# A change to a kernel

A Trainium2 kernel in raw Bass. Each change is traced through the code before it is run; then its result is given, and at the end why.

## The inputs

From the reference program:

~~~python
kernel_name = 'mk_adaln_attn_ffn_d1_seqx_r8_ba4d8b'
~~~

The reference program's inputs, by name, type and shape:

~~~text
x: float32 [8, 128, 512]
itok_B_0_23: int32 [8]
itok_B_4_50: int32 [8]
L0_cond_W: float32 [512, 512]
L0_cond_b: float32 [512]
L0_cond_lora_As: float32 [32, 512, 16]
L0_cond_lora_Bs: float32 [32, 16, 512]
L0_attn_scales_q: float32 [4, 4096]
L0_attn_scales_k: float32 [4, 1024]
L0_attn_scales_v: float32 [4, 1024]
L0_attn_scales_o: float32 [32, 512]
L0_attn_qw_q: int32 [512, 4096]
L0_attn_qw_k: int32 [512, 1024]
L0_attn_qw_v: int32 [512, 1024]
L0_attn_qw_o: int32 [4096, 512]
L0_cond2_A: float32 [64, 512, 16]
L0_cond2_B: float32 [64, 16, 512]
L0_ffn_gamma: float32 [512]
L0_ffn_beta: float32 [512]
L0_ffn_w1: float32 [512, 512]
L0_ffn_b1: float32 [512]
L0_ffn_w3: float32 [512, 512]
L0_ffn_b3: float32 [512]
~~~

## The kernel

This version passes the check below. Parts that the changes do not touch are left out, as marked.

~~~python
import concourse.bass as bass
from concourse import mybir
from contextlib import ExitStack
import numpy as np
F32 = mybir.dt.float32
F32R = mybir.dt.float32r
BF16 = mybir.dt.bfloat16
I32 = mybir.dt.int32
ALU = mybir.AluOpType
ACT = mybir.ActivationFunctionType
AX = mybir.AxisListType
P = 128
B = 8
D = 512
T = B * P
C = D // P
NH, NKV = 32, 8
REP = NH // NKV
R = 16
HALF = T // 2
HB = B // 2
ZERO = 8.0
SCALE = float(1.0 / np.sqrt(np.float32(P)))
MASKED = -3.0e38
MAGIC = 12582912.0
QMAX = 127.0
# ... lines 27 to 33 stand in the diff
    inv = (np.float32(1.0) / np.power(np.float32(10000.0), np.arange(0, P, 2, dtype=np.float32) / np.float32(P)))
    ang = (np.arange(P, dtype=np.float32)[None, :] * inv.astype(np.float32)[:, None]).astype(np.float32)
    t[:, K_COS:K_COS + P] = np.concatenate([np.cos(ang), np.cos(ang)], 0)
    t[:, K_SIN:K_SIN + P] = np.concatenate([-np.sin(ang), np.sin(ang)], 0)
    t[:, K_TRI:K_TRI + P] = np.where(np.arange(P)[:, None] >= np.arange(P)[None, :], 0.0, MASKED)
# ... lines 39 to 44 stand in the diff
    const_dram = nc.inline_tensor(shape_constants(), name="shape_constants").ap()
    ctx = ExitStack()
    with ctx:
        ctx.enter_context(nc.allow_non_contiguous_dma(reason="a bias of 512 values, one per partition"))
        def sb(name, shape, dt=F32):
            return ctx.enter_context(nc.sbuf_tensor(name, shape, dt))
        def sem(name):
            return ctx.enter_context(nc.semaphore(name))
        consts = sb("consts", [P, K_END])
        ident, ones = consts[:, K_ID:K_ID + P], consts[:, K_ONE:K_ONE + P]
# ... lines 55 to 63 stand in the diff
        ctx_hi = sb("ctx_hi", [P, 2, T], F32R)
        ctx_lo = sb("ctx_lo", [P, 2, T], F32R)
        wkv_i = sb("wkv_i", [P, 2, C, P], I32)
        wkv = sb("wkv", [P, 2, C, P], F32R)
# ... lines 68 to 72 left out
        kT = sb("kT", [P, T])
# ... lines 74 to 81 left out
        rope_s = sb("rope_s", [P, 2, HALF])
# ... lines 83 to 88 left out
        negmax = sb("negmax", [P, 2, HB])
        rowsum = sb("rowsum", [P, 2, HB])
        rowinv = sb("rowinv", [P, 2, HB])
# ... lines 92 to 94 left out
        ff_inv = sb("ff_inv", [P, 2, C])
# ... lines 96 to 99 left out
        WT = sb("WT", [P, C, D])
# ... lines 101 to 103 left out
        eight = [stage[:, b, :] for b in range(4)] + [raw_v[:, 0, :], raw_v[:, 1, :], v_flat[:, 0:D], v_flat[:, D:2 * D]]
        x_nat = eight
        W_nat = [raw_q[:, 0, :], raw_q[:, 1, :], raw_k[:, 0, :], raw_k[:, 1, :]]
        lA = qT[:, 0, 0:C * P].rearrange("p (c n) -> p c n", c=C)
# ... lines 108 to 114 stand in the diff
        sc_nat = rope_c[:, 0, :]
        so_nat = rope_c[0:NH, 1, :]
        low_h = kT[:, :]
        q_flat = qT[:, :, :].rearrange("p a (b i) -> p (a b) i", i=D)
        y_ln = eight
        resid = [q_flat[:, b, :] for b in range(4)] + [WT[:, b, :] for b in range(4)]
        y_tmp, y_h, y_g, y_out = (raw_q, raw_k), rope_c, rope_s, probsT
# ... lines 122 to 132 left out
        flow = [ctx.enter_context(nc.psum_tensor(f"flow{n}", [P, HALF], F32)) for n in range(2)]
        banks = [pair[n // 2][:, n % 2, :] for n in range(6)] + [flow[0][:, :], flow[1][:, :]]
        d_const, d_la, d_na, d_bias = sem("d_const"), sem("d_la"), sem("d_na"), sem("d_bias")
        d_w = [sem(f"d_w{n}") for n in range(C)]
        d_x = [sem(f"d_x{b}") for b in range(B)]
        d_tables = sem("d_tables")
        d_ids = sem("d_ids")
        d_sc, d_rows = sem("d_sc"), sem("d_rows")
        d_ff = [sem(f"d_ff{k}") for k in range(2 * C)]
        d_wk, d_wv, d_wq, d_wo = sem("d_wk"), sem("d_wv"), sem("d_wq"), [sem("d_wo0"), sem("d_wo1")]
        d_out = [sem("d_out0"), sem("d_out1")]
        consts_made, dve_own = sem("consts_made"), sem("dve_own")
        xT_done, xT_act, xT_dve = sem("xT_done"), sem("xT_act"), sem("xT_dve")
        WT_done, WT_act, WT_dve = sem("WT_done"), sem("WT_act"), sem("WT_dve")
# ... lines 147 to 152 stand in the diff
        early_proj, early_first, early_added = sem("early_proj"), sem("early_first"), sem("early_added")
        early_swap_q, early_swap_k = sem("early_swap_q"), sem("early_swap_k")
        early_cos, early_sin, early_scales = sem("early_cos"), sem("early_sin"), sem("early_scales")
        step_done, act_drained, dve_drained = sem("step_done"), sem("act_drained"), sem("dve_drained")
# ... lines 157 to 166 left out
        so_set, mask_made, table_set = sem("so_set"), sem("mask_made"), sem("table_set")
# ... lines 168 to 180 left out
        Q, K, V, O = "q", "k", "v", "o"
        PERIOD = [[(Q, 0), (O, 1), (Q, 1), (Q, 2), (Q, 3), (K, 0), (O, 2), (O, 3), (K, 1), (O, 0)],
                  [(Q, 0), (O, 1), (Q, 1), (Q, 2), (Q, 3), (K, 2), (O, 2), (O, 3), (K, 3), (O, 0)],
                  [(Q, 0), (O, 1), (Q, 1), (Q, 2), (Q, 3), (V, 0), (V, 1), (O, 2), (O, 3), (V, 2), (O, 0)],
                  [(Q, 0), (O, 1), (Q, 1), (Q, 2), (Q, 3), (V, 3), (O, 2), (O, 3), (O, 0)]]
        STEPS = [(h, s) for h in range(REP) for s in PERIOD[h]]
        SKIPPED = 3
        def present(h, s, first, last):
            if first and h == 0 and s[0] == O and s[1] > 0:
                return False
            return not (last and (s[0] in (K, V) or s[0] == Q and h >= 2))
# ... lines 192 to 221 left out
                return None
            return [(t[0] - REP, t[1]) for t in STEPS if pair_of(*t) == pair_of(h, s, last)][-1]
        STEPS_LOOP = steps_by(NKV - 1, REP - 1, (O, 0), False, True)
        DRAINS_LOOP = drains_by(NKV - 1, REP - 1, (O, 0), False, True)
# ... lines 226 to 231 stand in the diff
            body(0, True, False)
            with eng.Fori(1, NKV - 1) as g:
                body(g, False, False)
            body(NKV - 1, False, True)
        def wait(eng, s, n):
            if not isinstance(n, int) or n > 0:
                eng.wait_ge(s, n)
        half = [slice(0, HALF), slice(HALF, T)]
        def linear_bank(k):
            return banks[k]
        def raw(kind):
            return {K: raw_k, V: raw_v}.get(kind, raw_q)
        def early_home(kind, f):
            return raw_v[:, 1, :] if kind == Q and f else raw(kind)[:, f, :]
# ... lines 246 to 249 left out
        def seq(b):
            return slice(b * P, (b + 1) * P)
        def per_seq(ap):
            return ap.rearrange("p (b n) -> p b n", b=HB)
        def on_each_seq(table):
            return table.unsqueeze(1).broadcast_to([P, HB, P])
        block = ctx.enter_context(nc.Block())
        @block.sync
        def _(sp):
            for m, chosen in enumerate((ids_a, ids_b)):
                sp.dma_start(ids[0:1, m, :], chosen.unsqueeze(0)).then_inc(d_ids, 16)
# ... lines 261 to 269 stand in the diff
                wait(sp, wv_made, g)
                for j, (w, landed) in enumerate(((qw_k, d_wk), (qw_v, d_wv))):
                    sp.dma_start(wkv_i[:, j, :, :], w[:, bass.ds(g * P, P)].rearrange("(c p) n -> p c n", p=P)).then_inc(landed, 16)
            def load_q(g):
                wait(sp, wq_made, REP * g)
                sp.dma_start(wq_i[:, :, :], qw_q[:, bass.ds(g * REP * P, REP * P)].rearrange("(c p) n -> p c n", p=P)).then_inc(d_wq, 16)
            def load_output(g, h):
                m = REP * g + h
                wait(sp, wo_made, m - 1)
                sp.dma_start(wo_i[:, h % 2, :], qw_o[bass.ds(m * P, P), :]).then_inc(d_wo[h % 2], 16)
            load_kv(0)
            load_q(0)
            for b in range(B):
                ib = sp.value_load(ids[0:1, 1, b:b + 1], min_val=0, max_val=low_a.shape[0] - 1)
                sp.dma_start(nA[:, :, b * R:(b + 1) * R],
                             low_a[bass.ds(ib, 1), :, :].rearrange("a (c p) r -> p (a c) r", p=P)).then_inc(d_na, 16)
                sp.dma_start(nB[b * R:(b + 1) * R, :],
# ... lines 287 to 289 left out
            def swap_half(kind, u, f, *before):
                into, done = (swap_k, early_swap_k) if kind == K else (swap_q, early_swap_q)
                for w in before:
                    sp.wait_ge(*w)
                sp.wait_ge(early_added, 3 * u + 3)
                for a, b in ((0, P // 2), (P // 2, 0)):
                    sp.dma_start(into[a:a + P // 2, f, :], early_home(kind, f)[b:b + P // 2, :]).then_inc(done, 16)
            def swap(into, source, done):
                for a, b in ((0, P // 2), (P // 2, 0)):
                    sp.dma_start(into[a:a + P // 2, :, :], source[b:b + P // 2, :, :]).then_inc(done, 16)
            swap_half(K, 0, 0)
            swap_half(Q, 1, 0)
            swap_half(K, 2, 1, (early_swap_k, 32))
            swap_half(Q, 3, 1, (early_swap_q, 32))
            load_kv(1)
            for m, row in enumerate((gamma, beta, b1, b3)):
                sp.dma_start(rows[:, m, :], row.partition_broadcast(P)).then_inc(d_rows, 16)
            sp.wait_ge(early_sin, 4)
            sp.wait_ge(early_added, 15)
            swap(swap_q, raw_q, swapped_q)
            def body(g, first, last, loads=True):
                for h in range(REP):
# ... lines 312 to 316 left out
                    if present(h, (Q, 3), first, last):
                        sp.wait_ge(dve_drained, drains_by(g, h, (Q, 3), first, last))
                        wait(sp, q_sin, 2 * n + 2)
                        swap(swap_q, raw_q, swapped_q)
                    if h == 1 and not last:
                        if loads:
                            load_kv(g + 2)
                        sp.wait_ge(dve_drained, drains_by(g, h, (K, 3), first, last))
                        sp.wait_ge(k_roped, 2 * g + 2)
                        swap(swap_k, raw_k, swapped_k)
            body(0, True, False)
            with sp.Fori(1, NKV - 2) as g:
# ... lines 329 to 331 left out
            for b in range(B):
                sp.wait_ge(out_made, b + 1)
                sp.dma_start(out[b, :, :], y_out[:, b % 2, :]).then_inc(d_out[b % 2], 16)
            for s in d_out:
                sp.wait_ge(s, 16 * (B // 2))
        @block.gpsimd
        def _(pool):
            for c in range(C):
                pool.dma_start(W_nat[c], W[seq(c), :]).then_inc(d_w[c], 16)
# ... lines 341 to 345 left out
            pool.dma_start(bias_col[:, :], bias.rearrange("(c p) -> p c", p=P)).then_inc(d_bias, 16)
# ... lines 347 to 353 left out
            def early_part(table, source, into, f, done):
                pool.tensor_tensor(per_seq(into[:, f, :]), per_seq(source), on_each_seq(table), ALU.mult).then_inc(done, 1)
            def early_add(count, f, target, parts, done):
                pool.wait_ge(early_cos, count)
                pool.wait_ge(early_sin, count)
                pool.tensor_tensor(target[:, half[f]], parts[0][:, f, :], parts[1][:, f, :], ALU.add).then_inc(done, 1)
            for f in range(2):
                pool.wait_ge(early_added, 6 * f + 3)
                pool.wait_ge(early_swap_k, 32 * f + 32)
                early_part(cos, raw_k[:, f, :], raw_k, f, early_cos)
# ... lines 364 to 375 stand in the diff
                for h in range(REP):
                    n = REP * g + h
                    ahead = not (last and h == 3)
                    def q_part(table, source, into, ready, done, f):
                        pool.wait_ge(*ready)
                        wait(pool, q_roped, 2 * n + f + 1)
                        pool.tensor_tensor(per_seq(into[:, f, :]), per_seq(source[:, f, :]), on_each_seq(table), ALU.mult).then_inc(done, 1)
                    def q_cosine(f):
                        ready = (early_added, 15) if first and h == 0 else (dve_drained, drains_by(g, h - 1, (Q, 3), first, last))
                        q_part(cos, raw_q, rope_c, ready, q_cos, f)
                    def q_sine(f):
                        q_part(sin, swap_q, rope_s, (swapped_q, 32 * n + 32), q_sin, f)
                    def q_add(f):
                        pool.wait_ge(q_cos, 2 * n + f + 1)
                        pool.wait_ge(q_sin, 2 * n + f + 1)
                        pool.tensor_tensor(qT[:, (h + 1) % 2, half[f]], rope_c[:, f, :], rope_s[:, f, :], ALU.add).then_inc(q_roped, 1)
                    def k_cosine(f):
                        pool.wait_ge(swapped_k, 32 * g + 32)
                        pool.tensor_tensor(per_seq(raw_k[:, f, :]), per_seq(raw_k[:, f, :]), on_each_seq(cos), ALU.mult).then_inc(k_cos, 1)
                    def k_sine(f):
                        pool.wait_ge(swapped_k, 32 * g + 32)
                        pool.tensor_tensor(per_seq(swap_k[:, f, :]), per_seq(swap_k[:, f, :]), on_each_seq(sin), ALU.mult).then_inc(k_sin, 1)
                    def k_add(f):
# ... lines 399 to 401 left out
                        pool.tensor_tensor(kT[:, half[f]], raw_k[:, f, :], swap_k[:, f, :], ALU.add).then_inc(k_roped, 1)
                    def normalise(f):
                        pool.wait_ge(inv_done, 2 * n + f + 1)
                        pr = per_seq(probs[:, 0, f, :])
                        pool.tensor_tensor(pr, pr, rowinv[:, f, :].unsqueeze(2).broadcast_to([P, HB, P]), ALU.mult).then_inc(probs_done, 1)
# ... lines 407 to 439 left out
            for i in range(B + 5):
                if 2 <= i < B + 2:
                    b = i - 2
                    pool.wait_ge(ff_scaled[0], b + 1)
                    pool.tensor_tensor(y_h[:, b % 2, :], y_h[:, b % 2, :], rows[:, 2, :], ALU.add).then_inc(b1_added, 1)
                if i < B:
                    pool.wait_ge(res_kept, i + 1)
                    pool.tensor_tensor(resid[i], resid[i], rows[:, 3, :], ALU.add).then_inc(res_half, 1)
                if i >= 5:
# ... lines 449 to 453 left out
                    pool.tensor_tensor(y_out[:, b % 2, :], probs[:, 0, b % 2, :], resid[b], ALU.add).then_inc(out_made, 1)
        @block.scalar
        def _(act):
            act.dma_start(consts[:, 0:P], const_dram[:, 0:P]).then_inc(d_const, 16)
            def load_x(f):
                for b in range(HB * f, HB * f + HB):
                    act.dma_start(x_nat[b], x[b, :, :]).then_inc(d_x[b], 16)
            load_x(0)
            act.dma_start(consts[:, P:K_END], const_dram[:, P:K_END]).then_inc(d_tables, 16)
            load_x(1)
            def load_ff(k):
                act.dma_start(w_nat[k], (w1, w3)[k // C][seq(k % C), :]).then_inc(d_ff[k], 16)
# ... lines 466 to 469 left out
            def keep_x(b, bank):
                act.wait_ge(xT_done, b + 1)
                act.activation(accT[:, :, seq(b)], bank.rearrange("p (c n) -> p c n", c=C), ACT.Copy).then_inc(xT_act, 1)
            for c in range(0, C, 2):
                keep_x(c, banks[c])
                act.wait_ge(WT_done, c + 1)
                act.activation(WT[:, :, seq(c)], banks[4 + c].rearrange("p (c n) -> p c n", c=C), ACT.Copy).then_inc(WT_act, 1)
            def keep_weights(k):
                m, oc = k // C, k % C
                act.wait_ge(ffT_done, k // 2 + 1)
                act.activation(ffT[:, m, :, oc * P:(oc + 2) * P].rearrange("p c (k n) -> p c k n", k=2),
                               banks[7 - k // 2 % 2].bitcast(BF16).rearrange("p (k c n) -> p c k n", k=2, c=C),
                               ACT.Copy).then_inc(ffT_kept, 1)
            def keep_upper(k):
                f, c = k // C, k % C
                act.wait_ge(lin_done, k + 1)
# ... lines 486 to 500 stand in the diff
                landed, made = ((d_wk, wk_made), (d_wv, wv_made))[j]
                act.wait_ge(landed, 16 * g + 16)
                dequant(wkv[:, j, :, :], wkv_i[:, j, :, :], made)
# ... lines 504 to 506 left out
            def early(kind, u, f, n=0):
                act.wait_ge(early_proj, 4 * u + 1)
                act.activation(early_home(kind, f), banks[0], ACT.Copy,
                               scale=sc_now[:, scale_slot(kind, n), 0:1]).then_inc(early_first, 1)
            def early_wide(kind, u, into, n=0):
                act.wait_ge(early_proj, 4 * u + 1)
                act.activation(flat(raw(kind)[:, :, :]), flat(into[:, :, :]), ACT.Copy,
                               scale=sc_now[:, scale_slot(kind, n), 0:1]).then_inc(early_first, 1)
            def exps(n, f, bank):
                act.wait_ge(negmax_done, 2 * n + f + 1)
                for b in range(HB):
# ... lines 518 to 534 stand in the diff
            early(K, 2, 1)
            early(Q, 3, 1)
            act.wait_ge(early_proj, 16)
            dequant_q(0, 2)
            act.wait_ge(lowT_done, 1)
            act.activation(low_bT[:, :, :], banks[7].rearrange("p (c n) -> p c n", c=C), ACT.Copy).then_inc(lowT_kept, 1)
            act.wait_ge(lowT_done, 2)
            act.activation(low_aT[:, :], banks[4], ACT.Copy).then_inc(lowT_kept, 1)
            act.wait_ge(early_cos, 2)
            act.wait_ge(early_swap_q, 32)
            early_wide(Q, 4, Q_PAIRS[0], n=1)
# ... lines 546 to 548 left out
            for f in range(2):
                act.wait_ge(vT_done, f + 1)
                act.activation(v_now[:, HB * f:HB * f + HB, :], per_seq(banks[4 + f]), ACT.Copy).then_inc(v_kept, 1)
            def body(g, first, last):
                for h in range(REP):
                    n = REP * g + h
                    def drain_first(kind, n):
                        act.wait_ge(step_done, steps_by(g, h, (kind, 0), first, last))
                        act.activation(flat(raw(kind)[:, :, :]), flat(pair[pair_of(h, (kind, 0), last)][:, :, :]), ACT.Copy,
                                       scale=sc_now[:, scale_slot(kind, h), 0:1]).then_inc(act_drained, 1)
                    def keep_turned(f):
                        act.wait_ge(probsT_done, 2 * n + f + 1)
                        act.activation(probsT[:, f, :], flow[f][:, :], ACT.Copy).then_inc(probsT_kept, 1)
                    def keep_values(turned, f):
                        act.wait_ge(vT_done, 2 * turned + f + 1)
                        act.activation(v_now[:, HB * f:HB * f + HB, :], per_seq(flow[f][:, :]), ACT.Copy).then_inc(v_kept, 1)
                    def keep_upper_context(f):
                        act.wait_ge(pv_done, 2 * n + f + 1)
                        act.activation(ctx_hi[:, h % 2, half[f]], flow[f][:, :], ACT.Copy).then_inc(ctx_kept, 1)
# ... lines 568 to 571 left out
                    if present(h, (Q, 0), first, last) and not (first and h == 0):
# ... lines 573 to 576 left out
                    if present(h, (Q, 0), first, last):
# ... lines 578 to 580 left out
                        drain_first(Q, n + 2)
# ... lines 582 to 604 left out
            for b in range(B):
                act.wait_ge(resT_done, b + 1)
                act.activation(resid[b], banks[b], ACT.Copy).then_inc(res_kept, 1)
            def keep_yT(m, b):
                act.wait_ge(yT_done[m], b + 1)
                act.activation(y_qT[:, m, b % 2, :, :],
                               banks[4 * m + b % 2][:, 0:C * P // 2].bitcast(BF16).rearrange("p (c n) -> p c n", c=C),
                               ACT.Copy).then_inc(yT_kept[m], 1)
            def round_rows(m, b, src):
# ... lines 614 to 616 left out
                act.activation(y_tmp[m][:, b % 2, :], src, ACT.Identity, bias=magic,
                               scale=y_inv[:, m, b:b + 1]).then_inc(rounded[m], 1)
            def take_magic(m, b):
# ... lines 620 to 622 left out
                act.activation(y_q[:, m, b % 2, :], y_tmp[m][:, b % 2, :], ACT.Copy, bias=-MAGIC).then_inc(yq_made[m], 1)
# ... lines 624 to 644 left out
        def _(dve):
            own = [0]
            def link(ins):
                own[0] += 1
                ins.then_inc(dve_own, 1)
# ... lines 650 to 666 stand in the diff
            for c in range(1, C, 2):
                keep_x(c, banks[c])
                dve.wait_ge(WT_done, c + 1)
                dve.tensor_copy(WT[:, :, seq(c)], banks[4 + c].rearrange("p (c n) -> p c n", c=C)).then_inc(WT_dve, 1)
            def keep_scales():
                dve.wait_ge(scT_done, 1)
                dve.tensor_scalar(sc_cols[:, 0:NH, :], banks[6][:, 0:P].rearrange("p (g h) -> p h g", g=C), SCALE, None, ALU.mult).then_inc(scT_kept, 1)
                for j in range(2):
                    a = P + C * NKV * j
                    dve.tensor_copy(sc_cols[:, NH + NKV * j:NH + NKV * (j + 1), :],
# ... lines 677 to 711 stand in the diff
                for j in range(1, C):
                    dve.wait_ge(early_proj, 4 * u + j + 1)
                    if j > 1:
                        dve.wait_ge(early_added, 3 * u + j - 1)
                    dve.scalar_tensor_tensor(out=into, in0=banks[j], scalar=sc_now[:, scale_slot(kind, n), j:j + 1], in1=into,
                                             op0=ALU.mult, op1=ALU.add).then_inc(early_added, 1)
            def early_wide(kind, u, pairs, n=0):
                into = flat(raw(kind)[:, :, :])
                dve.wait_ge(early_first, u + 1)
                for j in range(1, C):
# ... lines 722 to 724 left out
                    dve.scalar_tensor_tensor(out=into, in0=flat(pairs[j][:, :, :]), scalar=sc_now[:, scale_slot(kind, n), j:j + 1],
                                             in1=into, op0=ALU.mult, op1=ALU.add).then_inc(early_added, 1)
            def maxima(n, f, last_head=False):
                dve.wait_ge(scores_done, 2 * n + f + 1)
# ... lines 729 to 739 stand in the diff
            early_wide(Q, 4, Q_PAIRS, n=1)
            early_wide(V, 5, V_PAIRS)
            maxima(0, 1)
            def body(g, first, last):
                for h in range(REP):
                    n = REP * g + h
                    def inverse(f):
                        dve.wait_ge(exp_done, 2 * n + f + 1)
                        dve.reciprocal(rowinv[:, f, :], rowsum[:, f, :]).then_inc(inv_done, 1)
                    def drain(kind, j):
# ... lines 750 to 758 left out
                        dve.scalar_tensor_tensor(out=into, in0=flat(pair[pair_of(h, (kind, j), last)][:, :, :]),
                                                 scalar=sc_now[:, scale_slot(kind, h), j:j + 1], in1=into,
                                                 op0=ALU.mult, op1=ALU.add).then_inc(dve_drained, 1)
                    def add_output(c):
# ... lines 763 to 769 left out
                        a = accT[:, c, :]
                        dve.scalar_tensor_tensor(out=a, in0=flat(pair[pair_of(h, (O, c), last)][:, :, :]),
                                                 scalar=so_now[:, (h if c == 0 else h - 1) % 2, c:c + 1],
                                                 in1=a, op0=ALU.mult, op1=ALU.add).then_inc(dve_drained, 1)
                    def split_context(f):
                        dve.wait_ge(ctx_kept, 2 * n + f + 1)
                        dve.tensor_tensor(ctx_lo[:, h % 2, half[f]], flow[f][:, :], ctx_hi[:, h % 2, half[f]],
                                          ALU.subtract).then_inc(ctx_split, 1)
# ... lines 778 to 783 left out
                    for j in range(1, C):
                        drain(Q, j)
# ... lines 786 to 810 left out
            for i, c in enumerate(range(1, C)):
                dve.wait_ge(step_done, STEPS_LOOP + i + 1)
                dve.wait_ge(dve_drained, drains_by(NKV - 1, REP - 1, (O, c), False, True))
                a = accT[:, c, :]
                dve.scalar_tensor_tensor(out=a, in0=flat(pair[TAIL_PAIR[c]][:, :, :]), scalar=so_now[:, (NH - 1) % 2, c:c + 1],
                                         in1=a, op0=ALU.mult, op1=ALU.add).then_inc(dve_drained, 1)
            for f in range(2):
                dve.wait_ge(lowh_done, f + 1)
                dve.tensor_tensor(per_seq(low_h[:, half[f]]), per_seq(flow[f][:, :]),
                                  low_mask[:, HB * f:HB * f + HB].unsqueeze(2).broadcast_to([P, HB, P]),
                                  ALU.mult).then_inc(lowh_kept, 1)
            for b in range(B):
                dve.wait_ge(low_done, b + 1)
                ins = dve.bn_stats(stats[:, b, :], banks[b])
                if b == B - 1:
                    link(ins)
            for b in range(B):
                ins = dve.bn_aggr(moments[:, b, :], stats[:, b, :])
                if b == B - 1:
                    link(ins)
            link(dve.tensor_scalar(var[:, :], moments[:, :, 1], EPS, None, ALU.add))
            dve.tensor_scalar(rstd[:, 2, :], var[:, :], 0.5, None, ALU.mult).then_inc(var_done, 1)
            dve.wait_ge(std_done, 1)
            link(dve.reciprocal(rstd[:, 0, :], std[:, :]))
            link(dve.tensor_tensor(rstd[:, 1, :], rstd[:, 0, :], rstd[:, 0, :], ALU.mult))
            link(dve.tensor_tensor(rstd[:, 1, :], rstd[:, 1, :], rstd[:, 2, :], ALU.mult))
            link(dve.tensor_scalar(rstd[:, 1, :], rstd[:, 1, :], -1.0, 1.5, ALU.mult, ALU.add))
            link(dve.tensor_tensor(rstd[:, 0, :], rstd[:, 0, :], rstd[:, 1, :], ALU.mult))
            dve.wait_ge(d_rows, 64)
            for b in range(B):
                dve.scalar_tensor_tensor(out=y_ln[b], in0=banks[b], scalar=moments[:, b, 0:1], in1=rows[:, 0, :],
                                         op0=ALU.subtract, op1=ALU.mult).then_inc(ln_done, 1)
            def find_top(m, b, src):
                top = y_max[:, m, b:b + 1]
                link(dve.tensor_reduce(top, src, AX.X, ALU.max, apply_absolute_value=True))
                link(dve.tensor_scalar(y_scale[:, m, b:b + 1], top, 1.0 / QMAX, TINY, ALU.mult, ALU.max))
                dve.reciprocal(y_inv[:, m, b:b + 1], y_scale[:, m, b:b + 1]).then_inc(top_found[m], 1)
            def clip(m, b):
                dve.wait_ge(rounded[m], b + 1)
                t = y_tmp[m][:, b % 2, :]
                dve.tensor_scalar(t, t, MAGIC + QMAX, MAGIC - QMAX, ALU.min, ALU.max).then_inc(clipped[m], 1)
            def scale_product(m, b, out):
                dve.wait_ge(ff_done[m], b + 1)
                dve.scalar_tensor_tensor(out=out, in0=banks[4 * m + 2 + b % 2], scalar=y_scale[:, m, b:b + 1],
                                         in1=ff_row[:, m, :], op0=ALU.mult, op1=ALU.mult).then_inc(ff_scaled[m], 1)
            for i in range(B + 5):
# ... lines 857 to 861 left out
                if i < B:
                    dve.wait_ge(ln_done, i + 1)
                    link(dve.scalar_tensor_tensor(out=y_ln[i], in0=y_ln[i], scalar=rstd[:, 0, i:i + 1], in1=rows[:, 1, :],
                                                  op0=ALU.mult, op1=ALU.add))
# ... lines 866 to 879 left out
        def _(pe):
            pe.wait_ge(d_const, 16)
            def turn_x(b, bank):
                pe.wait_ge(d_x[b], 16)
# ... lines 884 to 893 stand in the diff
                for c in range(C):
                    mm = pe.transpose(banks[4 + o][:, seq(c)], W_nat[o][:, seq(c)], ident)
                mm.then_inc(WT_done, 1)
            def turn_scales():
# ... lines 898 to 904 left out
                for c in range(C):
                    a = P + 2 * C * NKV + NH * c
                    mm = pe.transpose(banks[6][:, a:a + NH], so_nat[:, seq(c)], ident[0:NH, 0:NH])
                mm.then_inc(scT_done, 1)
            def turn_weights(k):
                pe.wait_ge(ffq_made, k + 2)
                if k >= 4:
                    pe.wait_ge(ffT_kept, k // 2 - 1)
                bank = banks[7 - k // 2 % 2].bitcast(BF16)
                for i in range(2):
                    for c in range(C):
                        mm = pe.transpose(bank[:, (i * C + c) * P:(i * C + c + 1) * P], w_rounded[k + i][:, seq(c)], ident_b[:, :])
                mm.then_inc(ffT_done, 1)
            def linear(k):
# ... lines 919 to 928 stand in the diff
            pe.wait_ge(WT_dve, 2)
            linear(0)
            for b in range(HB, B):
                turn_x(b, banks[b])
            for k in range(1, C):
                linear(k)
            turn_scales()
            pe.wait_ge(xT_dve, 4)
# ... lines 937 to 950 stand in the diff
                        wait(pe, early_first, u)
                    else:
                        wait(pe, early_added, 3 * (u - 1) + j)
# ... lines 954 to 956 left out
                    pe.matmul(banks[j], w, h_hi[:, j, half[f]], start=True, stop=False)
                    pe.matmul(banks[j], w, h_lo[:, j, half[f]], start=False, stop=True).then_inc(early_proj, 1)
            def scores(f, par, bank):
                pe.matmul(bank, ident_b[:, :], on_each_seq(tri_b[:, :]), start=True, stop=False)
                for b in range(HB):
                    t = seq(HB * f + b)
                    mm = pe.matmul(bank[:, seq(b)], qT[:, par, t], kT[:, t], start=False, stop=(b == HB - 1))
                mm.then_inc(scores_done, 1)
            def turn_values(f, bank):
                for b in range(HB):
                    mm = pe.transpose(bank[:, seq(b)], raw_v[:, f, seq(b)], ident)
                mm.then_inc(vT_done, 1)
            def double_step(into, w, upper, lower):
                for f in range(2):
                    pe.matmul(into[:, f, :], w, upper[:, half[f]], start=True, stop=False)
                    mm = pe.matmul(into[:, f, :], w, lower[:, half[f]], start=False, stop=True)
                mm.then_inc(step_done, 1)
            def early_wide(kind, j, into):
                w = wkv[:, 1, j, :] if kind == V else wq[:, 1, j, :]
                for f in range(2):
                    pe.matmul(into[:, f, :], w, h_hi[:, j, half[f]], start=True, stop=False)
# ... lines 978 to 996 stand in the diff
                pe.matmul(banks[4 + m], ones, diag[:, m, :], start=True, stop=True).then_inc(ffrow_done, 1)
            pe.wait_ge(lo_made, 2 * C)
            early_project(K, 2, 1)
            early_project(Q, 3, 1)
# ... lines 1001 to 1004 left out
            for c in range(C):
                mm = pe.transpose(banks[7][:, seq(c)], nB[:, seq(c)], ident)
            mm.then_inc(lowT_done, 1)
            pe.wait_ge(ffrow_kept, 2)
            for c in range(C):
                mm = pe.transpose(banks[4][:, seq(c)], nA[:, c, :], ident)
            mm.then_inc(lowT_done, 1)
# ... lines 1012 to 1014 left out
            early_wide(Q, 0, Q_PAIRS[0])
            pe.wait_ge(early_added, 12)
            early_wide(Q, 1, Q_PAIRS[1])
            pe.wait_ge(lowT_kept, 2)
            early_wide(Q, 2, Q_PAIRS[2])
            pe.wait_ge(early_first, 5)
            early_wide(Q, 3, Q_PAIRS[3])
# ... lines 1022 to 1033 left out
            def body(g, first, last):
                for h in range(REP):
# ... lines 1036 to 1045 left out
                    def project(kind, j):
                        if not present(h, (kind, j), first, last):
                            return
                        if j == 0:
                            ready, count = {Q: (wq_made, n + 3), K: (wk_made, g + 2), V: (wv_made, g + 2)}[kind]
                            pe.wait_ge(ready, count)
                        w = {Q: wq[:, h % 2, j, :], K: wkv[:, 0, j, :], V: wkv[:, 1, j, :]}[kind]
                        free_pair(kind, j)
                        double_step(pair[pair_of(h, (kind, j), last)], w, h_hi[:, j, :], h_lo[:, j, :])
                    def output(c):
# ... lines 1056 to 1062 left out
                        double_step(pair[pair_of(h, (O, c), last)], wo[:, slot, seq(c)], ctx_hi[:, slot, :], ctx_lo[:, slot, :])
                    def turn_probs(f):
# ... lines 1065 to 1067 left out
                        for b in range(HB):
                            mm = pe.transpose(flow[f][:, seq(b)], probs[:, 0, f, seq(b)], ident)
                        mm.then_inc(probsT_done, 1)
                    def context(f):
# ... lines 1072 to 1074 left out
                        for b in range(HB):
                            mm = pe.matmul(flow[f][:, seq(b)], v_now[:, HB * f + b, :], probsT[:, f, seq(b)],
                                           start=(b == 0), stop=(b == HB - 1), skip_group_check=True)
                        mm.then_inc(pv_done, 1)
# ... lines 1079 to 1096 left out
                    project(Q, 0)
                    output(1)
                    project(Q, 1)
                    project(Q, 2)
                    if not last:
                        turn_probs(0)
                    project(Q, 3)
# ... lines 1104 to 1142 left out
            for c in range(1, C):
# ... lines 1144 to 1146 left out
                double_step(pair[TAIL_PAIR[c]], wo[:, slot, seq(c)], ctx_hi[:, slot, :], ctx_lo[:, slot, :])
            for c in range(C):
                pe.wait_ge(dve_drained, DRAINS_LOOP + c)
                for f in range(2):
                    mm = pe.matmul(flow[f][:, :], low_bT[:, c, :], accT[:, c, half[f]], start=(c == 0), stop=(c == C - 1))
                    if c == C - 1:
                        mm.then_inc(lowh_done, 1)
            pe.wait_ge(lowh_kept, 2)
            for b in range(B):
                pe.matmul(banks[b], low_h[:, seq(b)], low_aT[:, :], start=True, stop=True).then_inc(low_done, 1)
            for b in range(B):
                pe.wait_ge(ln_done, b + 1)
                for c in range(C):
                    mm = pe.transpose(banks[b][:, seq(c)], accT[:, c, seq(b)], ident)
                mm.then_inc(resT_done, 1)
            def turn_rows(m, b):
# ... lines 1163 to 1167 left out
                for c in range(C):
                    mm = pe.transpose(banks[4 * m + b % 2][:, c * P // 2:(c + 1) * P // 2].bitcast(BF16), y_q[:, m, b % 2, seq(c)], ident_b[:, :])
                mm.then_inc(yT_done[m], 1)
            def layer(m, b):
# ... lines 1172 to 1174 left out
                for c in range(C):
                    mm = pe.matmul(banks[4 * m + 2 + b % 2], y_qT[:, m, b % 2, c, :], ffT[:, m, c, :],
                                   start=(c == 0), stop=(c == C - 1))
                mm.then_inc(ff_done[m], 1)
# ... lines 1179 to 1191 left out
def kernel(**inputs):
# ... lines 1193 to 1196 left out
    for name in _INS:
        a = np.ascontiguousarray(inputs[name])
# ... lines 1199 to 1204 left out
~~~

## The check

Each version is built for the chip and then run in the instruction-level simulator with its race detector on. The run must end, and the outputs must be finite and agree with the reference within bounds. A version can fail by a data race, a semaphore race, a deadlock, NaN or inf, wrong values, a read of memory that it has not written, or a refusal by the build. The simulator fills memory that was never written with NaN and refuses most reads of bytes that still belong to an earlier tile.

## Change 1, to the kernel above

~~~diff
--- before.py
+++ after.py
@@ -27,7 +27,7 @@
 EPS = 1e-5
 TINY = 1e-8
 K_ID, K_COS, K_SIN, K_TRI, K_ONE, K_BLK = 0, P, 2 * P, 3 * P, 4 * P, 5 * P
-K_MAG, K_END = K_BLK + B, K_BLK + B + 1
+K_MAG, K_PAR, K_END = K_BLK + B, K_BLK + B + 1, K_BLK + B + 3
 def shape_constants():
     t = np.zeros((P, K_END), np.float32)
     t[:, K_ID:K_ID + P] = np.eye(P, dtype=np.float32)
@@ -39,6 +39,7 @@
     t[:, K_ONE:K_ONE + P] = 1.0
     t[:, K_BLK:K_BLK + B] = np.arange(P)[:, None] // R == np.arange(B)[None, :]
     t[:, K_MAG] = MAGIC
+    t[:, K_PAR:K_PAR + 2] = np.arange(P)[:, None] // R % 2 == np.arange(2)[None, :]
     return t
 def build(nc, x, ids_a, ids_b, W, bias, lora_a, lora_b, sc_q, sc_k, sc_v, sc_o, qw_q, qw_k, qw_v, qw_o,
           low_a, low_b, gamma, beta, w1, b1, w3, b3, out):
@@ -55,9 +56,10 @@
         cos, sin = consts[:, K_COS:K_COS + P], consts[:, K_SIN:K_SIN + P]
         low_mask = consts[:, K_BLK:K_BLK + B]
         magic = consts[:, K_MAG:K_MAG + 1]
+        parity = consts[:, K_PAR:K_PAR + 2]
         ident_b = sb("ident_b", [P, P], BF16)
         tri_b = sb("tri_b", [P, P], BF16)
-        lora_mask = sb("lora_mask", [P, B])
+        lora_parity = sb("lora_parity", [P, 2])
         accT = sb("accT", [P, C, T])
         h_hi = sb("h_hi", [P, C, T], F32R)
         h_lo = sb("h_lo", [P, C, T], F32R)
@@ -108,7 +110,7 @@
         lB = qT[:, 0, C * P:C * P + D]
         nA = qT[:, 1, 0:C * P].rearrange("p (c n) -> p c n", c=C)
         nB = qT[:, 1, C * P:C * P + D]
-        uT = kT[:, :]
+        uT = rope_s[:, 0, 0:2 * P]
         w_nat = [probs[:, i, j, :] for i in range(2) for j in range(2)] + [swap_q[:, 0, :], swap_q[:, 1, :], swap_k[:, 0, :], swap_k[:, 1, :]]
         w_rounded = [w_q[:, k, :] for k in range(4)] + [y_qT[:, m, k, :, :].rearrange("p c n -> p (c n)") for m in range(2) for k in range(2)]
         diag = probsT[:, :, :]
@@ -147,6 +149,7 @@
         scT_done, scT_kept = sem("scT_done"), sem("scT_kept")
         u_done, u_kept = sem("u_done"), sem("u_kept")
         lin_done, hi_made, lo_made = sem("lin_done"), sem("hi_made"), sem("lo_made")
+        ff_top, ff_rounded, ff_clipped = sem("ff_top"), sem("ff_rounded"), sem("ff_clipped")
         ffq_made, ffT_done, ffT_kept = sem("ffq_made"), sem("ffT_done"), sem("ffT_kept")
         diag_made, ffrow_done, ffrow_kept = sem("diag_made"), sem("ffrow_done"), sem("ffrow_kept")
         lowT_done, lowT_kept = sem("lowT_done"), sem("lowT_kept")
@@ -226,6 +229,11 @@
         Q_PAIRS = [pair[0], pair[1], pair[2], pair[0]]
         V_PAIRS = [pair[1], pair[2], pair[0], pair[1]]
         TAIL_PAIR = {1: 0, 2: 2, 3: 1}
+        STRIP = 2 * R
+        STRIPS = [slice(STRIP * q, STRIP * q + STRIP) for q in range(HB)]
+        def lora_place(b):
+            a = STRIP * (b % HB) + R * (b // HB)
+            return slice(a, a + R)
         def score_bank(f, last_head):
             return pair[2][:, f, :] if last_head else flow[f][:, :]
         def over_groups(eng, body):
@@ -261,9 +269,9 @@
             sp.wait_ge(d_ids, 32)
             for b in range(B):
                 ia = sp.value_load(ids[0:1, 0, b:b + 1], min_val=0, max_val=lora_a.shape[0] - 1)
-                sp.dma_start(lA[:, :, b * R:(b + 1) * R],
+                sp.dma_start(lA[:, :, lora_place(b)],
                              lora_a[bass.ds(ia, 1), :, :].rearrange("a (c p) r -> p (a c) r", p=P)).then_inc(d_la, 16)
-                sp.dma_start(lB[b * R:(b + 1) * R, :],
+                sp.dma_start(lB[lora_place(b), :],
                              lora_b[bass.ds(ia, 1), :, :].rearrange("a r o -> (a r) o")).then_inc(d_la, 16)
             def load_kv(g):
                 wait(sp, wk_made, g)
@@ -364,12 +372,10 @@
                 early_part(sin, swap_k[:, f, :], swap_k, f, early_sin)
                 pool.wait_ge(early_added, 6 * f + 6)
                 early_part(cos, early_home(Q, f), rope_c, f, early_cos)
-                pool.wait_ge(lin_done, C)
                 early_add(2 * f + 1, f, kT, (raw_k, swap_k), k_roped)
                 pool.wait_ge(early_swap_q, 32 * f + 32)
                 early_part(sin, swap_q[:, f, :], rope_s, f, early_sin)
-                pool.wait_ge(lin_done, 2 * C if f else C)
-                pool.wait_ge(u_done, 2)
+                pool.wait_ge(lin_done, 2 * C)
                 early_add(2 * f + 2, f, qT[:, 0, :], (rope_c, rope_s), q_roped)
             copy_scale(0, 2, q_scale_set)
             def body(g, first, last):
@@ -486,15 +492,20 @@
                 act.activation(h_hi[:, c, half[f]], linear_bank(k), ACT.Identity, bias=bias_col[:, c:c + 1]).then_inc(hi_made, 1)
             for k in range(C, 2 * C):
                 load_ff(k)
+            def round_weights(k):
+                m, c = k // C, k % C
+                act.wait_ge(ff_top, k + 1)
+                act.activation(w_nat[k], w_nat[k], ACT.Identity, bias=magic, scale=ff_inv[:, m, c:c + 1]).then_inc(ff_rounded, 1)
+            def take_weights(k):
+                act.wait_ge(ff_clipped, k + 1)
+                act.activation(w_rounded[k], w_nat[k], ACT.Copy, bias=-MAGIC).then_inc(ffq_made, 1)
             keep_x(4, banks[4])
             keep_x(6, banks[6])
-            keep_weights(0)
-            keep_weights(2)
-            keep_weights(4)
-            act.wait_ge(d_bias, 16)
-            for k in range(C):
-                keep_upper(k)
-            keep_weights(6)
+            act.wait_ge(d_tables, 16)
+            round_weights(0)
+            for k in range(4):
+                round_weights(k + 1)
+                take_weights(k)
             def dequant(dst, src, made):
                 act.activation(dst, src, ACT.Copy, bias=-ZERO).then_inc(made, 1)
             def dequant_kv(g, j):
@@ -518,17 +529,29 @@
                     e = act.activation(probs[:, 0, f, seq(b)], bank[:, seq(b)], ACT.Exp,
                                        bias=negmax[:, f, b:b + 1], accum_out=rowsum[:, f, b:b + 1])
                 e.then_inc(exp_done, 1)
+            keep_weights(0)
+            round_weights(5)
+            take_weights(4)
+            keep_weights(2)
+            act.wait_ge(d_bias, 16)
+            for k in range(C):
+                keep_upper(k)
+            round_weights(6)
+            take_weights(5)
             dequant_kv(0, 0)
             dequant_q(0, 0)
+            round_weights(7)
+            take_weights(6)
             act.wait_ge(early_scales, 3)
             early(K, 0, 0)
-            keep_upper(C)
-            early(Q, 1, 0)
-            keep_upper(C + 1)
+            take_weights(7)
+            keep_weights(4)
+            keep_weights(6)
             dequant_kv(0, 1)
             dequant_q(0, 1)
-            keep_upper(C + 2)
-            keep_upper(C + 3)
+            for k in range(C, 2 * C):
+                keep_upper(k)
+            early(Q, 1, 0)
             for m in range(2):
                 act.wait_ge(ffrow_done, m + 1)
                 act.activation(ff_row[:, m, :], banks[4 + m], ACT.Copy).then_inc(ffrow_kept, 1)
@@ -650,17 +673,17 @@
                 dve.wait_ge(dve_own, own[0])
             dve.wait_ge(d_const, 16)
             dve.tensor_copy(ident_b[:, :], ident).then_inc(consts_made, 1)
-            def quantise_weights(k):
+            def find_scale(k):
                 m, c = k // C, k % C
                 src, scale, inv = w_nat[k], ff_scale[:, m, c:c + 1], ff_inv[:, m, c:c + 1]
                 dve.wait_ge(d_ff[k], 16)
                 link(dve.tensor_reduce(inv, src, AX.X, ALU.max, apply_absolute_value=True))
                 link(dve.tensor_scalar(scale, inv, 1.0 / QMAX, TINY, ALU.mult, ALU.max))
-                link(dve.reciprocal(inv, scale))
-                link(dve.tensor_scalar(src, src, inv, MAGIC, ALU.mult, ALU.add))
-                link(dve.tensor_scalar(src, src, MAGIC + QMAX, MAGIC - QMAX, ALU.min, ALU.max))
-                dve.tensor_scalar(w_rounded[k], src, MAGIC, None, ALU.subtract).then_inc(ffq_made, 1)
+                dve.reciprocal(inv, scale).then_inc(ff_top, 1)
                 dve.tensor_scalar(diag[:, m, seq(c)], ident, scale, None, ALU.mult).then_inc(diag_made, 1)
+            def clip_weights(k):
+                dve.wait_ge(ff_rounded, k + 1)
+                dve.tensor_scalar(w_nat[k], w_nat[k], MAGIC + QMAX, MAGIC - QMAX, ALU.min, ALU.max).then_inc(ff_clipped, 1)
             def keep_x(b, bank):
                 dve.wait_ge(xT_done, b + 1)
                 dve.tensor_copy(accT[:, :, seq(b)], bank.rearrange("p (c n) -> p c n", c=C)).then_inc(xT_dve, 1)
@@ -677,35 +700,38 @@
                                     banks[6][:, a:a + C * NKV].rearrange("p (g h) -> p h g", g=C)).then_inc(scT_kept, 1)
                 a = P + 2 * C * NKV
                 dve.tensor_copy(so_cols[:, :, :], banks[6][:, a:a + C * NH].rearrange("p (c h) -> p h c", c=C)).then_inc(scT_kept, 1)
-            def keep_lora_rows(f):
-                dve.wait_ge(u_done, f + 1)
-                dve.tensor_tensor(per_seq(uT[:, half[f]]), per_seq(banks[4 + f]),
-                                  lora_mask[:, HB * f:HB * f + HB].unsqueeze(2).broadcast_to([P, HB, P]),
-                                  ALU.mult).then_inc(u_kept, 1)
+            def keep_lora_rows():
+                dve.wait_ge(u_done, HB)
+                dve.tensor_tensor(uT.rearrange("p (j n) -> p j n", j=2), banks[4][:, 0:2 * P].rearrange("p (j n) -> p j n", j=2),
+                                  lora_parity[:, :].unsqueeze(2).broadcast_to([P, 2, P]), ALU.mult).then_inc(u_kept, 1)
             def keep_rest(k):
                 f, c = k // C, k % C
                 dve.wait_ge(hi_made, k + 1)
                 dve.scalar_tensor_tensor(out=h_lo[:, c, half[f]], in0=linear_bank(k), scalar=bias_col[:, c:c + 1],
                                          in1=h_hi[:, c, half[f]], op0=ALU.add, op1=ALU.subtract).then_inc(lo_made, 1)
             dve.wait_ge(d_tables, 16)
-            dve.tensor_scalar(lora_mask[:, :], low_mask, 2.0, None, ALU.mult).then_inc(mask_made, 1)
+            dve.tensor_scalar(lora_parity[:, :], parity, 2.0, None, ALU.mult).then_inc(mask_made, 1)
             dve.tensor_copy(tri_b[:, :], consts[:, K_TRI:K_TRI + P]).then_inc(consts_made, 1)
             dve.wait_ge(mask_made, 1)
-            quantise_weights(0)
-            quantise_weights(1)
+            find_scale(0)
             keep_x(5, banks[5])
             keep_x(7, banks[7])
-            quantise_weights(2)
-            quantise_weights(3)
-            quantise_weights(4)
+            find_scale(1)
+            for k in range(2, 5):
+                clip_weights(k - 2)
+                find_scale(k)
+            clip_weights(3)
+            find_scale(5)
             keep_scales()
-            quantise_weights(5)
-            keep_lora_rows(0)
-            quantise_weights(6)
-            keep_lora_rows(1)
-            quantise_weights(7)
+            clip_weights(4)
+            keep_lora_rows()
+            find_scale(6)
+            clip_weights(5)
             for k in range(C):
                 keep_rest(k)
+            find_scale(7)
+            clip_weights(6)
+            clip_weights(7)
             def early_groups(kind, u, f, n=0):
                 into = early_home(kind, f)
                 dve.wait_ge(early_first, u + 1)
@@ -729,11 +755,9 @@
                 dve.tensor_reduce(negmax[:, f, :], per_seq(score_bank(f, last_head)), AX.X, ALU.max, negate=True).then_inc(negmax_done, 1)
             dve.wait_ge(early_scales, 3)
             early_groups(K, 0, 0)
-            keep_rest(C)
+            for k in range(C, 2 * C):
+                keep_rest(k)
             early_groups(Q, 1, 0)
-            keep_rest(C + 1)
-            keep_rest(C + 2)
-            keep_rest(C + 3)
             early_groups(K, 2, 1)
             early_groups(Q, 3, 1)
             maxima(0, 0)
@@ -884,10 +908,14 @@
                 for c in range(C):
                     mm = pe.transpose(bank[:, seq(c)], x_nat[b][:, seq(c)], ident)
                 mm.then_inc(xT_done, 1)
-            def lora_rows(f):
+            def lora_rows():
                 for c in range(C):
-                    mm = pe.matmul(banks[4 + f], lA[:, c, :], accT[:, c, half[f]], start=(c == 0), stop=(c == C - 1))
-                mm.then_inc(u_done, 1)
+                    tokens = accT[:, c, :].rearrange("p (j b n) -> p b j n", j=2, b=HB)
+                    for q in range(HB):
+                        mm = pe.matmul(banks[4][STRIPS[q], 0:2 * P].rearrange("p (j n) -> p j n", j=2), lA[:, c, STRIPS[q]],
+                                       tokens[:, q, :, :], start=(c == 0), stop=(c == C - 1), skip_group_check=True)
+                        if c == C - 1:
+                            mm.then_inc(u_done, 1)
             for o in range(C):
                 turn_x(o, banks[o])
                 pe.wait_ge(d_w[o], 16)
@@ -919,10 +947,15 @@
                 f, o = k // C, k % C
                 for c in range(C):
                     pe.matmul(linear_bank(k), WT[:, c, seq(o)], accT[:, c, half[f]], start=(c == 0), stop=False)
-            def linear_lora(k):
-                f, o = k // C, k % C
-                pe.wait_ge(u_kept, f + 1)
-                pe.matmul(linear_bank(k), lB[:, seq(o)], uT[:, half[f]], start=False, stop=True).then_inc(lin_done, 1)
+            def linear_lora(f):
+                pe.wait_ge(u_kept, 1)
+                for s in range(HB):
+                    for o in range(C):
+                        q = (o + s) % HB
+                        mm = pe.matmul(linear_bank(C * f + o)[:, seq(q)], lB[STRIPS[q], seq(o)], uT[STRIPS[q], seq(f)],
+                                       start=False, stop=(s == HB - 1), skip_group_check=True)
+                        if s == HB - 1:
+                            mm.then_inc(lin_done, 1)
             pe.wait_ge(xT_act, 2)
             pe.wait_ge(xT_dve, 2)
             pe.wait_ge(WT_act, 2)
@@ -937,14 +970,10 @@
             pe.wait_ge(consts_made, 2)
             turn_weights(0)
             pe.wait_ge(d_la, 16 * 2 * B)
-            lora_rows(0)
+            lora_rows()
             pe.wait_ge(scT_kept, 4)
             turn_weights(2)
-            lora_rows(1)
-            turn_weights(4)
-            for k in range(C):
-                linear_lora(k)
-            turn_weights(6)
+            linear_lora(0)
             def early_project(kind, u, f, n=0):
                 for j in range(C):
                     if j == 0:
@@ -978,19 +1007,18 @@
                     mm = pe.matmul(into[:, f, :], w, h_lo[:, j, half[f]], start=False, stop=True)
                 mm.then_inc(early_proj, 1)
             linear(4)
-            linear_lora(4)
             pe.wait_ge(lo_made, C)
             pe.wait_ge(wk_made, 1)
             early_project(K, 0, 0)
+            turn_weights(4)
+            turn_weights(6)
             linear(5)
-            linear_lora(5)
+            pe.wait_ge(ffT_kept, 4)
+            linear(6)
+            linear(7)
+            linear_lora(1)
             pe.wait_ge(wq_made, 1)
             early_project(Q, 1, 0)
-            pe.wait_ge(ffT_kept, 4)
-            linear(6)
-            linear_lora(6)
-            linear(7)
-            linear_lora(7)
             pe.wait_ge(diag_made, 2 * C)
             pe.wait_ge(lo_made, C + 2)
             for m in range(2):
~~~

### Trace

1. The hunks in order.
- Constants: `K_PAR` adds two columns at the end of `consts`, and `K_END` grows by 2. Column j is 1 where `p // 16 % 2 == j`.
- `lora_mask` [P,8] becomes `lora_parity` [P,2], and `uT` moves from `kT` to `rope_s[:, 0, 0:256]`.
- Three semaphores are added: `ff_top`, `ff_rounded`, `ff_clipped`.
- `STRIPS` and `lora_place` are new, and the SP loads of `lA` and `lB` go to `lora_place(b)`.
- Pool: the `lin_done, C` wait before the `kT` add is removed. Before the `qT` add, the wait becomes `lin_done >= 8` and the `u_done` wait is dropped.
- ACT: `round_weights` and `take_weights` are new, with a reordered sequence.
- DVE: `find_scale` and `clip_weights` replace `quantise_weights`, `keep_lora_rows` runs once, and the order changes.
- PE: `lora_rows` uses column strips of bank 4, `linear_lora(f)` uses row strips, and the order changes.

2. Placement arithmetic. `lora_place(0)`=0:16, `lora_place(3)`=96:112, `lora_place(4)`=16:32, `lora_place(7)`=112:128. The eight slices cover all 128 columns of `lA` and rows of `lB`, and the count `16 * 2 * B` is unchanged. Strip q therefore holds sequences q and q+4.
`tokens[:, q, :, :]` reads token j*512+q*128+n, which is sequence q+4j. The output is [32, 2, 128], matching `banks[4][STRIPS[q], 0:256]`.
Parity keeps rows 0-15 of a strip for j=0 and rows 16-31 for j=1, times 2. `linear_lora(f)` reads `uT[STRIPS[q], seq(f)]` and adds into columns `seq(q)` of bank 4f+o, which are sequence 4f+q. For f=1, q=2 that is sequence 6, in rows 80:96, which is `lora_place(6)`=80:96. The values are right.

3. Do the four strip groups in bank 4 clear each other's bits? Each has `start=(c == 0)` and they interleave. The outputs start at partitions 0, 32, 64, 96 with M=32, so each owns a quadrant. The Trainium skill's PSUM page says the zero region is the bank times the written quadrants and that groups in different quadrants are independent. Closed.

4. Do row strips collide in a bank? The same page warns that TensorE writes from different row tiles into one bank and quadrant collide. With `q = (o + s) % HB`, s=0 issues (bank 0,q0),(1,q1),(2,q2),(3,q3), and s=1 issues (0,q1),(1,q2),(2,q3),(3,q0). The write (0,q1) reuses row tile 1, last held by (1,q1), which was issued after (0,q0). The Trainium skill's TensorE page states that matmuls start and end in program order, so (0,q0) has finished when (1,q1) has. At s=3, (3,q2) follows (2,q2), after (3,q1) of s=2. Each bank keeps one row tile at a time.
Accumulation: `linear` opened all 512 columns with `start=True`, so every bit is set and the strips add. The stop falls on a sub-range, as in the existing `scores`; how `skip_group_check` together with the earlier open group is treated is not visible. Start partitions 0/32/64/96 are legal tile positions.

5. Are all of `accT`'s inputs ready for `lora_rows`, which now reads both halves at once? DVE's copies: `pe.wait_ge(xT_dve, 4)`. ACT's copies 4 and 6: `turn_weights(0)` waits `ffq_made >= 2`, and that semaphore now comes from `take_weights` on ACT, issued after `keep_x(4)` and `keep_x(6)` on a strict FIFO. This also frees bank 4. Closed.

6. Does `uT` in `rope_s` meet Pool's sine writes? `early_part(sin, swap_q[:, f, :], rope_s, f, early_sin)` at f=0 waits `early_swap_q >= 32`. That swap waits `early_added >= 6`, so the last product of unit 1 must be done, and PE issues `early_project(Q, 1, 0)` after `linear_lora(1)`. The last read of `uT` is thus before the write. DVE writes `uT` before `u_kept`, and PE waits for it. Other early writes of `rope_s[:, 0, :]` could only stand in omitted lines; none is printed.

7. Removed Pool waits. `kT` held `uT` only; its printed alias `low_h` is late, so its add needs no `lin_done`. The `qT[:, 0, :]` add overwrites `lA` (f=0) and `lB` (f=1). `lin_done >= 8` is the end of `linear_lora(1)`, and `u_kept` sat between `u_done` and the first `linear_lora`. Both readers are finished.

8. Is any weight overwritten by a swap? `w_nat[6]` is `swap_k[:, 0, :]`. `swap_half(K, 0, 0)` waits `early_added >= 3`, which needs `early_first >= 1` from `early(K, 0, 0)`. `take_weights(6)` precedes that on ACT. `w_nat[7]` is read by `take_weights(7)`, after `early(K, 0, 0)`, but its half is written only after unit 2's `early(K, 2, 1)`, later on ACT. `w_nat[4]` and `[5]` are taken earlier still. Closed.

9. Weight pipeline data. `find_scale` puts a `link` behind the max and the scale, so `reciprocal` and `diag` read finished values. `ff_top` then releases ACT, `ff_rounded` the clip, `ff_clipped` the take. Each counter has one engine incrementing in k order. `magic` is covered by ACT's `d_tables` wait. `Identity` gives x*inv+MAGIC and `Copy` subtracts MAGIC, the same form as `round_rows`.

10. Deadlock, DVE against ACT.
- Opening: find 0 lets round 0 run; find 1 lets round 1; clip 0 lets take 0. Middle trip k=3: clip 1 needs round 1, find 3 lets round 3, take 2 needs clip 2, which needs round 2 only.
- Then round 4/take 3 need find 4 and clip 3. `keep_weights(0)` needs takes 0-1 through PE. Round 5 needs find 5, issued before `keep_scales`; take 4 needs clip 4, which needs round 4.
- `keep_weights(2)` needs `turn_weights(2)`: takes up to 3, `scT_kept` 4. `keep_lora_rows` needs `u_done` 4.
- `keep_upper(0..3)` needs `u_kept` 1; of DVE's find 6 and clip 5, only clip 5 needs round 5, already issued. `keep_rest(0..3)` follows.
- Round 6 needs find 6, take 5 needs clip 5. Round 7 needs find 7, after `keep_rest(3)`. Clips 6 and 7 need rounds 6 and 7, and take 6 needs clip 6. No cycle.

11. Deadlock, PE tail. `early_project(K, 0, 0)` needs `lo_made` 4. ACT's `early(K, 0, 0)` comes before take 7, and PE reaches `turn_weights(6)` (needs `ffq_made` 8) only after that projection. `keep_weights(4)` and `(6)` give `ffT_kept` 4, then `linear(6)`, `linear(7)`, `linear_lora(1)`. `keep_upper(4..7)` and `keep_rest(4..7)` run before the Q unit on both engines. `diag_made` 8 comes from find 7. Closes.

12. Bank reuse. `linear(4)` into bank 4 follows `u_kept`. `linear(5)` follows `xT_dve` 4. Banks 6 and 7 wait `ffT_kept` 4. The ffrow matmuls into banks 4 and 5 wait `lo_made` 6, which are `keep_rest(4)` and `(5)`. Banks 0-3 wait `lo_made` 4 before unit 0. Nothing is open.

13. Weighing. No fault was found. The riskiest new access is `uT` in `rope_s`, closed by `swap_half`'s `sp.wait_ge(early_added, 3 * u + 3)` at u=1. What remains is unseen treatment of the strip matmuls. The forecast is a pass.

Verdict before the run: it passes the check (chance of passing: 84 in 100).

### Result

The version failed with a data race.

~~~text
PsumBankConflict: PSUM bank conflict (core 0): PE WRITE(pair0) and the earlier PE WRITE(pair0) both use PSUM bank 0, partitions 0-31, and nothing orders them: the earlier instruction is PE instruction #104 and engine PE is only synchronized with PE instructions through #95. PSUM collision: two Tensor Engine matmuls from different row tiles (stationary operands at SBUF partitions 0 and 32, tiling mode 32x128) write the same PSUM bank quadrant (partitions 0-127 and 0-127) without ordering. The PE array runs different row tiles of one tiling mode concurrently; on trn2 this is NRT error 1004 (PSUM_COLLISION) at 4 or more fp32 columns per matmul and silently wrong sums at 1-2 columns.
Prior Instruction I-3006 :  PE Matmult wait:S[u_kept]>=1 out=[dt.float32@pair0_set:[[1024, 128], [1, 128]]] in=[dt.float32@rope_s_set:[[1024, 32], [1, 128]], dt.float32@qT_set+512:[[2048, 32], [1, 128]]] start_tensor_calc=False stop_tensor_calc=False tile_size=(32, 128) tile_position=(0, 0) 
Current Instruction I-3010 :  PE Matmult out=[dt.float32@pair0_set+128:[[1024, 128], [1, 128]]] in=[dt.float32@rope_s_set+32768:[[1024, 32], [1, 128]], dt.float32@qT_set+66048:[[2048, 32], [1, 128]]] start_tensor_calc=False stop_tensor_calc=False tile_size=(32, 128) tile_position=(32, 0) 
~~~

## Trying a fix

The message names two writes of `linear_lora(0)` into bank 0. I-3006 is s=0, o=0: q=0, operands at partition 0, row tile (0, 0). I-3010, four matmuls later, is s=1, o=0: q=1, operands at partition 32, columns from 128, row tile (32, 0). The rotation `q = (o + s) % HB` gives each bank another row tile every round, and `linear_lora` waits only for `u_kept` at its head. Disjoint columns and queue order do not separate row tiles in one bank. The change's row strips brought this in; banks 4 to 7 have it too. Each round must wait until the previous round's matmuls have completed. A semaphore on the matmuls, waited for at each round's head, supplies this for both calls. `lora_rows` uses column strips in separate quadrants and needs nothing.

~~~diff
--- before.py
+++ after.py
@@ -151,4 +151,5 @@
         lin_done, hi_made, lo_made = sem("lin_done"), sem("hi_made"), sem("lo_made")
         ff_top, ff_rounded, ff_clipped = sem("ff_top"), sem("ff_rounded"), sem("ff_clipped")
+        strips_done = sem("strips_done")
         ffq_made, ffT_done, ffT_kept = sem("ffq_made"), sem("ffT_done"), sem("ffT_kept")
         diag_made, ffrow_done, ffrow_kept = sem("diag_made"), sem("ffrow_done"), sem("ffrow_kept")
@@ -951,10 +952,10 @@
                 pe.wait_ge(u_kept, 1)
                 for s in range(HB):
+                    wait(pe, strips_done, C * ((HB - 1) * f + s))
                     for o in range(C):
                         q = (o + s) % HB
                         mm = pe.matmul(linear_bank(C * f + o)[:, seq(q)], lB[STRIPS[q], seq(o)], uT[STRIPS[q], seq(f)],
                                        start=False, stop=(s == HB - 1), skip_group_check=True)
-                        if s == HB - 1:
-                            mm.then_inc(lin_done, 1)
+                        mm.then_inc(lin_done if s == HB - 1 else strips_done, 1)
             pe.wait_ge(xT_act, 2)
             pe.wait_ge(xT_dve, 2)
~~~

Rounds 0 to 2 of each call add 4 each. The waits are for 4, 8, 12 in the first call and 12, 16, 20, 24 in the second, each exactly what has been issued, so none can deadlock and no increment is left uncounted. Round 3 still raises `lin_done` once per bank, eight in all. The four banks of a round remain free to run together. The remaining risk is one more semaphore, or a later fault that this stop hid. Chance of passing: 87 in 100.

The patched version stopped with an error in the simulator.

~~~text
RuntimeError: Attempt to read from psum tensor pair0 but that data is in the middle of an accumulation group. 
~~~

### A second try, on top of the first

The first try's cause held: the collision is gone, and a fault it hid now shows. The new message, which names no instruction, says that data of `pair0` was read inside an open accumulation group; that is likely `keep_upper(0)` or `keep_upper(1)`. `linear` opens each bank with `start=True` on full tiles and without `skip_group_check`. Since the change its only `stop=True` comes from a 32-row strip of 128 columns with `skip_group_check=True`. `scores` also stops on a sub-range but without that flag, so the flag, or the strip's tile, likely keeps the stop from closing the group. The closing matmul has to be of the kind that opened it. Holding back `linear`'s last 128-row product until after the strips supplies this over all 512 columns, in banks 0 to 7.

~~~diff
--- before.py
+++ after.py
@@ -947,15 +947,19 @@
             def linear(k):
                 f, o = k // C, k % C
-                for c in range(C):
+                for c in range(C - 1):
                     pe.matmul(linear_bank(k), WT[:, c, seq(o)], accT[:, c, half[f]], start=(c == 0), stop=False)
             def linear_lora(f):
                 pe.wait_ge(u_kept, 1)
                 for s in range(HB):
-                    wait(pe, strips_done, C * ((HB - 1) * f + s))
+                    wait(pe, strips_done, C * (HB * f + s))
                     for o in range(C):
                         q = (o + s) % HB
                         mm = pe.matmul(linear_bank(C * f + o)[:, seq(q)], lB[STRIPS[q], seq(o)], uT[STRIPS[q], seq(f)],
-                                       start=False, stop=(s == HB - 1), skip_group_check=True)
-                        mm.then_inc(lin_done if s == HB - 1 else strips_done, 1)
+                                       start=False, stop=False, skip_group_check=True)
+                        mm.then_inc(strips_done, 1)
+                pe.wait_ge(strips_done, C * HB * (f + 1))
+                for o in range(C):
+                    pe.matmul(linear_bank(C * f + o), WT[:, C - 1, seq(o)], accT[:, C - 1, half[f]],
+                              start=False, stop=True).then_inc(lin_done, 1)
             pe.wait_ge(xT_act, 2)
             pe.wait_ge(xT_dve, 2)
~~~

The closing product is a plain full-tile matmul over the whole bank, so the group closes whether state is kept by bank, column or tile. Each call raises `strips_done` by 16, and the waits for 16 and 32 count all strips. `lin_done` still rises four times per call, and the sums keep every product once. `WT` and `accT` are unchanged until then. The risk is an objection to unflagged strips' successors in the group, or another hidden fault. Chance of passing: 84 in 100.

The patched version passed the check.

The run confirms that the patched version passes the simulator and its race detector; it was not run on a chip. Completion waits between rounds cure the collision and keep the row strips. They give up overlap between rounds: a strip needs only the earlier strip in its own bank, yet it waits for all four. "The closing matmul has to be of the kind that opened it" goes too far: `scores` opens on a whole bank and closes on 128 columns. Whether the flag or the tile mattered was not tested alone.

## Why change 1 failed

The rule is in the Trainium skill's PSUM page: different row tiles may not access one bank at the same time, and software must order them. Before the change every product of `linear` and `linear_lora` took all 128 rows, so these groups had one row tile, and the LoRA product closed the group over the whole bank without `skip_group_check`.

The unordered code is a chip hazard by that rule: its strips write 128 fp32 columns, enough for error 1004 if they overlap. Whether these two, four issues apart, would overlap was not run.

The second fault was in the group's bookkeeping. A group opened by an unflagged `start=True` must be closed, as the simulator counts it, before an engine reads its data. The strips' flagged `stop=True` did not do that, and an unflagged stop over the whole bank did. The same page says that `last_mm` has no observable effect on hardware, so this second message is about the simulator's rule and not about wrong sums. The stop flags also order nothing between row tiles; here the completion waits do.

The trace in hindsight. Step 4 went wrong. It raised the right collision, then closed it with "matmuls start and end in program order, so (0,q0) has finished when (1,q1) has." That orders starts among starts and ends among ends: (0,q0) ends before (1,q1), but no wait makes (0,q1) start after either has ended. "Each bank keeps one row tile at a time" was therefore unsupported. The Trainium skill's TensorE page has different row tiles running concurrently, with starts about 4 ns apart. Sharing row tile 1 with (1,q1) is not a completion wait on (0,q0), and the check does not accept it as one.

The step's s=3 example is also false: (2,q2) is issued at s=0, and row tile 2 was last held by (0,q2) of s=2, issued before (3,q1). So the reuse argument does not even apply to (3,q2). The missing wait was visible before the run, and step 13's pass rests on step 4.

The second fault lay in what step 4 called "not visible": `skip_group_check` together with the earlier open group. Its comparison, "as in the existing `scores`", missed that `scores` carries no such flag. Step 13 did name this treatment as the remaining risk. The patched version passes with an unflagged stop over the whole bank. Step 3 holds: its strips are column tiles writing separate quadrants.

To carry over. When a PE product is split into row tiles of one tiling mode that write one PSUM bank and quadrant, look for a completion wait or an explicit drain between writes from different row tiles. In-order start and end, or rotating the tiles over banks, is not that wait. Then check that the accumulation group is still closed, as the simulator counts it, before an engine reads its data; here an unflagged stop over the whole bank did that.
